# A change to a kernel

A Trainium2 kernel in raw Bass. Each change is traced through the code before it is run; then its result is given, and at the end why.

## The inputs

From the reference program:

~~~python
kernel_name = 'mk_xattn_ffn_d1_seqx_r8_c6ff44'
~~~

The reference program's inputs, by name, type and shape:

~~~text
x: float32 [64, 64, 128]
ctx_1024: float32 [64, 64, 128]
mask_1x1xSxS2_bk1: bool [1, 1, 64, 64]
mask_BxS2_bf0: bool [64, 64]
L0_xattn_Wq: float32 [128, 128]
L0_xattn_bq: float32 [128]
L0_xattn_Wk: float32 [128, 128]
L0_xattn_bk: float32 [128]
L0_xattn_Wv: float32 [128, 128]
L0_xattn_bv: float32 [128]
L0_ffn_w1: float32 [512, 128]
L0_ffn_b1: float32 [512]
L0_ffn_w2: float32 [128, 512]
L0_ffn_b2: float32 [128]
~~~

## The kernel

This version passes the check below. Parts that the changes do not touch are left out, as marked.

~~~python
from contextlib import ExitStack
import concourse.bass as bass
from concourse import mybir
ALU = mybir.AluOpType
ACT = mybir.ActivationFunctionType
F32 = mybir.dt.float32
F16 = mybir.dt.float16
F8 = mybir.dt.float8e4
U8 = mybir.dt.uint8
AX_X = mybir.AxisListType.X
B, S, D, H, HD = 64, 64, 128, 16, 8
FF = 4 * D
HALF = 4
GB = 2 * HALF
GT = GB * S
NG = B // GB
TERMS = 3
# ... lines 18 to 22 left out
STACK_IN = 16 * 6
VC = HD + 1
def constant_rows():
    import numpy as np
    out = np.zeros((2, 128 - ROW_MAX, HALF, 2, S), np.float16)
    for half in range(2):
# ... lines 29 to 31 left out
        for p in range(S):
            out[0, ROW_MASK - ROW_MAX + p, :, half, p] = MASKED
            out[1, ROW_MASK - ROW_MAX + p, :, half, p] = 2 * MASKED
    return out.reshape(2, 128 - ROW_MAX, 2 * HALF * S)
def xattn_ffn(nc, x, ctx_in, mask_q, mask_t, key_mask, wq, bq, wk, bk, wv, bv, w1, b1, w2, b2,
              ident, ident16, diag_rows, out):
    with ExitStack() as stack:
        def sb(name, shape, dt):
            return stack.enter_context(nc.sbuf_tensor(name, shape, dt))
        def psum(name, shape, dt):
# ... lines 42 to 49 stand in the diff
        id16_sb = sb("id16_sb", [128, 128], F16)
        wq_sb, wk_sb, wv_sb = (sb(n, [128, D], F32) for n in ("wq_sb", "wk_sb", "wv_sb"))
        bq_sb, bk_sb = (sb(n, [128, 1], F32) for n in ("bq_sb", "bk_sb"))
        bv_sb = sb("bv_sb", [128, D], F32)
        w1_sb = sb("w1_sb", [128, FF], F32)
        b1_sb = sb("b1_sb", [128, 4], F32)
        w2_sb = sb("w2_sb", [128, 4, D], F32)
        w2_q = sb("w2_q", [128, 4, D], F8)
        b2_sb = sb("b2_sb", [1, D], F32)
        b2_q = sb("b2_q", [1, 4, D], F16)
# ... lines 60 to 63 left out
        x_all = sb("x_all", [128, NG * HALF, D], F32)
        y_sb = sb("y_sb", [128, HALF, D], F32)
        ctx_sb = sb("ctx_sb", [128, HALF, D], F32)
        stats = [sb(f"stats{n}", [128, HALF, 6], F32) for n in range(2)]
        mean_var = [sb(f"mean_var{n}", [128, HALF, 2], F32) for n in range(2)]
        var_eps = [sb(f"var_eps{n}", [128, HALF], F32) for n in range(2)]
        minus_half = sb("minus_half", [128, HALF], F32)
        rstd = [sb(f"rstd{n}", [128, HALF], F32) for n in range(2)]
        normed = [sb(f"normed{n}", [128, HALF, D], F32) for n in range(2)]
# ... lines 73 to 79 stand in the diff
        q_diag = sb("q_diag", [128, H, HALF, 2, S], F16)
        k_diag = sb("k_diag", [128, H, HALF, 2, S], F16)
        row_max = sb("row_max", [128, HALF, H], F32)
# ... lines 83 to 90 stand in the diff
        attn = sb("attn", [128, HALF, 2, 8 * HD], F32)
        h_q = sb("h_q", [128, 4, GT], F8)
        ffn16 = sb("ffn16", [128, HALF, D], F16)
        ps_s1 = psum("ps_s1", [128, 2, 512], F32)
        ps_s2 = psum("ps_s2", [128, 2, 512], F32)
        ps_pv = psum("ps_pv", [128, 2, 512], F32)
        ps_a = psum("ps_a", [128, 512], F32)
        ps_c = psum("ps_c", [128, 512], F32)
# ... lines 99 to 106 left out
        rstd_done = [sem("rstd_done0"), sem("rstd_done1")]
        normed_done = [sem("normed_done0"), sem("normed_done1")]
        ctx_t_ps, ctx_t_ready = sem("ctx_t_ps"), sem("ctx_t_ready")
        normed_t_ps = [sem("normed_t_ps0"), sem("normed_t_ps1")]
        normed_t_ready = [sem("normed_t_ready0"), sem("normed_t_ready1")]
        k_ps, k_hi_ready, k_lo_ready = sem("k_ps"), sem("k_hi_ready"), sem("k_lo_ready")
        q_ps, q_hi_ready, q_lo_ready = sem("q_ps"), sem("q_hi_ready"), sem("q_lo_ready")
        v_ps, v32_ready, v_hi_ready, v_ready = sem("v_ps"), sem("v32_ready"), sem("v_hi_ready"), sem("v_ready")
        k_stored, q_stored = sem("k_stored"), sem("q_stored")
        s1_in, s2_in, max_rows_in, max_rows_stored = (
            sem("s1_in"), sem("s2_in"), sem("max_rows_in"), sem("max_rows_stored"))
        s1_ps, max_done, neg_hi_done, neg_lo_done = sem("s1_ps"), sem("max_done"), sem("neg_hi_done"), sem("neg_lo_done")
        max_t_ps, max_rows_ready = sem("max_t_ps"), sem("max_rows_ready")
        s2_ps, exp_done, p_hi_done, p_lo_done = sem("s2_ps"), sem("exp_done"), sem("p_hi_done"), sem("p_lo_done")
        pv_ps, sum_done, inv_done, attn_q_done = sem("pv_ps"), sem("sum_done"), sem("inv_done"), sem("attn_q_done")
        attn_in, x1_done = sem("attn_in"), sem("x1_done")
        f1_ps, h_done, f2_ps, ffn16_done, y_done, y_out = (
            sem("f1_ps"), sem("h_done"), sem("f2_ps"), sem("ffn16_done"), sem("y_done"), sem("y_out"))
        passed_sp, passed_act, passed_pool, passed_dve = (
            sem("passed_sp"), sem("passed_act"), sem("passed_pool"), sem("passed_dve"))
        def later(i):
            return not isinstance(i, int) or i >= 0
        def token_tiles(ap, g, half):
            rows = ap.rearrange("(n j) s d -> s n j d", j=HALF)
            return rows[:, bass.ds(2 * g + half, 1)]
        def part(t, half):
            return t[half * S:(half + 1) * S]
        block = stack.enter_context(nc.Block())
        @block.sync
        def _(sp):
            def load(dst, src, signal):
                sp.dma_start(dst, src).then_inc(signal, 16)
            def load_x(g, signal):
                for half in range(2):
                    load(x_all[half * S:(half + 1) * S, bass.ds(g * HALF, HALF), :].unsqueeze(1), token_tiles(x, g, half), signal)
            def load_ctx(g):
                if later(g - 1):
                    sp.wait_ge(ctx_t_ps, g)
                for half in range(2):
                    load(part(ctx_sb, half).unsqueeze(1), token_tiles(ctx_in, g, half), ctx_loaded)
            def store_parts(g, scratch, hi, lo, hi_ready, lo_ready, order, stored):
# ... lines 148 to 154 stand in the diff
                    [2, H, HALF * S])
            def km_diag(g):
                return km_scratch[1].rearrange("(g j) s -> g (j s)", j=GB)[bass.ds(g, 1)].unsqueeze(1).broadcast_to(
                    [1, H, GT])
# ... lines 159 to 166 stand in the diff
                if later(g - 1):
                    sp.wait_ge(s1_ps, 8 * g)
                sp.sem_inc(passed_sp, 1)
                sp.wait_ge(q_stored, 48 * (g + 1))
                sp.wait_ge(k_stored, 48 * (g + 1))
                load_stacks(g, k_flat, q_diag, k_scratch, q_scratch, s1_in)
            def load_s2(g):
# ... lines 174 to 187 stand in the diff
                load(q_flat[ROW_MAX:ROW_MAX + 4], max_scratch.rearrange("n p h t -> (n p) h t"), max_rows_in)
            def regroup_attention(g):
                sp.wait_ge(attn_q_done, 4 * (g + 1))
                if later(g - 1):
                    sp.wait_ge(x1_done, g)
                for head_half in range(2):
                    for half in range(2):
                        load(part(attn, half)[:, :, head_half],
                             part(attn_q, head_half)[:, half].rearrange("p j h d -> p j (h d)"), attn_in)
            def store_y(g):
                sp.wait_ge(y_done, g + 1)
                for half in range(2):
                    load(token_tiles(out, g, half), part(y_sb, half).unsqueeze(1), y_out)
# ... lines 201 to 207 left out
            for g in range(1, NG):
                load_x(g, x_rest_in)
            sp.wait_ge(q_zeroed, 1)
            sp.wait_ge(k_zeroed, 1)
            for n, diag in enumerate((q_diag, k_diag)):
                load(diag[ROW_MAX:128].rearrange("p h j n s -> p h (j n s)"),
                     diag_rows[n].unsqueeze(1).broadcast_to([128 - ROW_MAX, H, GT]), consts_in)
            sp.wait_ge(km_ready, 1)
            load(km_scratch.rearrange("o b s -> b o s"), km16[:], km_stored)
# ... lines 217 to 247 stand in the diff
            nc.gpsimd.dma_start(mask_sb[ROW_MASK:128, 0], mask_q).then_inc(masks_in, 16)
            nc.gpsimd.dma_start(mask_sb[ROW_MASK:128, 1], mask_t).then_inc(masks_in, 16)
# ... lines 250 to 355 stand in the diff
                if later(g - 1):
                    dve.wait_ge(rstd_done[n], g)
                dve.sem_inc(passed_dve, 1)
                for j in range(HALF):
                    nc.vector.bn_stats(stats[n][:, j], x_all[:, bass.ds(g * HALF + j, 1), :].rearrange("p a d -> p (a d)")).then_inc(bn_done[n], 1)
                dve.wait_ge(bn_done[n], HALF * (g + 1))
                dve.sem_inc(passed_dve, 1)
                for j in range(HALF):
                    nc.vector.bn_aggr(mean_var[n][:, j], stats[n][:, j]).then_inc(mv_done[n], 1)
                dve.wait_ge(mv_done[n], HALF * (g + 1))
                nc.vector.tensor_scalar(var_eps[n][:], mean_var[n][:, :, 1], EPS, None, ALU.add).then_inc(var_done[n], 1)
            def norm_apply(g, n):
                dve.wait_ge(rstd_done[n], g + 1)
                if later(g - 1):
                    dve.wait_ge(normed_t_ps[n], g)
                for j in range(HALF):
                    nc.vector.tensor_scalar(normed[n][:, j], x_all[:, bass.ds(g * HALF + j, 1), :].rearrange("p a d -> p (a d)"),
                                            mean_var[n][:, j, 0:1], rstd[n][:, j:j + 1], ALU.subtract,
                                            ALU.mult).then_inc(normed_done[n], 1)
            def low_part(g, low, ready, bias, high, hi_ready, stored):
                dve.wait_ge(hi_ready, g + 1)
                if later(g - 1):
                    dve.wait_ge(stored, 48 * g)
                nc.vector.scalar_tensor_tensor(out=low[:], in0=ps_a[:], scalar=bias[:, 0:1], in1=high[:],
# ... lines 380 to 404 stand in the diff
                                        ps_s1[:, n % 2].rearrange("p (h k) -> p h k", h=8), AX_X,
                                        ALU.max).then_inc(max_done, 1)
            def negate_maxima(i):
                dve.wait_ge(max_done, 8 * (i + 1))
                if later(i - 1):
                    dve.wait_ge(max_t_ps, i)
                nc.vector.tensor_scalar(neg_max[:, :, 0], row_max[:], -1.0 / MAX_SCALE, None, ALU.mult).then_inc(neg_hi_done, 1)
# ... lines 412 to 424 stand in the diff
                for head_half in range(2):
                    nc.vector.tensor_scalar(part(p_sum, head_half), part(products, head_half)[:, :, :, :, head_half, HD],
                                            1e-30, None, ALU.max).then_inc(sum_done, 1)
                dve.wait_ge(sum_done, 4 * i + 2 * pair + 2)
                nc.vector.reciprocal(p_inv[:], p_sum[:]).then_inc(inv_done, 1)
                dve.wait_ge(inv_done, 2 * i + pair + 1)
                for head_half in range(2):
# ... lines 432 to 437 left out
                    ins.then_inc(attn_q_done, 1)
            def residual(i):
                dve.wait_ge(attn_in, 64 * (i + 1))
                xs = x_all[:, bass.ds(i * HALF, HALF), :]
                nc.vector.tensor_tensor(xs, xs, attn[:].rearrange("p j m c -> p j (m c)"), ALU.add).then_inc(x1_done, 1)
                dve.wait_ge(x1_done, i + 1)
                norm_stats(i, 1)
            def add_ffn(i):
                dve.wait_ge(ffn16_done, i + 1)
                if later(i - 1):
                    dve.wait_ge(y_out, 32 * i)
                nc.vector.tensor_tensor(y_sb[:], x_all[:, bass.ds(i * HALF, HALF), :], ffn16[:], ALU.add).then_inc(y_done, 1)
            nc.vector.memset(q_diag[:].rearrange("p h j n s -> p (h j n s)"), 0.0).then_inc(q_zeroed, 1)
            nc.vector.memset(k_flat[32:64].rearrange("p h t -> p (h t)"), MASKED).then_inc(mask_rows_set, 1)
            nc.vector.memset(q_flat[32:64].rearrange("p h t -> p (h t)"), 2 * MASKED).then_inc(mask_rows_set, 1)
# ... lines 453 to 455 left out
            for n, flat in enumerate((k_flat, q_flat)):
                nc.vector.tensor_scalar(flat[ROW_MASK:128].rearrange("p h (j s) -> p (h j) s", s=S),
                                        mask_sb[ROW_MASK:128, n].unsqueeze(1).broadcast_to([S, H * HALF, S]),
# ... lines 459 to 510 stand in the diff
                return t[:].rearrange("p (j n s) -> p n j s", j=HALF, n=2)
            def context(g):
# ... lines 513 to 523 stand in the diff
                pe.wait_ge(k_lo_ready, g + 1)
                pe.wait_ge(k_hi_ready, g + 1)
                for j in range(HALF):
                    last = nc.tensor.matmul(ps_a[:, j * 128:(j + 1) * 128], ctx_t[:, j * 128:(j + 1) * 128], wv_sb[:],
                                            start=True, stop=True)
                last.then_inc(v_ps, 1)
            def transpose_normed(g, n, ps):
                pe.wait_ge(normed_done[n], HALF * (g + 1))
# ... lines 532 to 540 stand in the diff
                j = n // 2
                if n == 0:
                    pe.wait_ge(s1_in, STACK_IN * (i + 1))
                if later(i - 1) or n >= 2:
                    pe.wait_ge(max_done, 8 * i + n - 1)
                for h in range(8):
                    head = 8 * (n % 2) + h
                    last = nc.tensor.matmul(ps_s1[:, n % 2, h * S:(h + 1) * S], q_diag[:, head, j].rearrange("p n s -> p (n s)"),
                                            k_flat[:, head, j * S:(j + 1) * S], start=True, stop=True)
# ... lines 550 to 596 stand in the diff
                                 skip_group_check=True)
                for j in range(HALF):
                    for c in range(4):
                        last = nc.tensor.matmul(ps_c[:, j * D:(j + 1) * D], h_q[:, c, j * 128:(j + 1) * 128], w2_q[:, c],
# ... lines 601 to 651 stand in the diff
    from concourse.bass_utils import run_bass_kernel_spmd
    def by_feature_of_head(w):
        return w.reshape(H, HD, -1).transpose(1, 0, 2).reshape(D, -1)
    a = {k: np.asarray(v) for k, v in inputs.items()}
    mask = a["mask_1x1xSxS2_bk1"].reshape(S, S)
# ... lines 657 to 685 left out
~~~

## The check

Each version is built for the chip and then run in the instruction-level simulator with its race detector on. The run must end, and the outputs must be finite and agree with the reference within bounds. A version can fail by a data race, a semaphore race, a deadlock, NaN or inf, wrong values, a read of memory that it has not written, or a refusal by the build. The simulator fills memory that was never written with NaN and refuses most reads of bytes that still belong to an earlier tile.

## Change 1, to the kernel above

~~~diff
--- before.py
+++ after.py
@@ -42,8 +42,8 @@
             return stack.enter_context(nc.psum_tensor(name, shape, dt))
         def sem(name):
             return stack.enter_context(nc.semaphore(name))
-        q_scratch = nc.dram_tensor("q_scratch", [2, TERMS * HD, H, HALF * S], F16, kind="Internal").ap()
-        k_scratch = nc.dram_tensor("k_scratch", [2, TERMS * HD, H, HALF * S], F16, kind="Internal").ap()
+        q_scratch = nc.dram_tensor("q_scratch", [NG, 2, TERMS * HD, H, HALF * S], F16, kind="Internal").ap()
+        k_scratch = nc.dram_tensor("k_scratch", [NG, 2, TERMS * HD, H, HALF * S], F16, kind="Internal").ap()
         km_scratch = nc.dram_tensor("km_scratch", [2, B, S], F16, kind="Internal").ap()
         max_scratch = nc.dram_tensor("max_scratch", [2, 2, H, HALF * S], F16, kind="Internal").ap()
         id_sb = sb("id_sb", [128, 128], F32)
@@ -73,7 +73,7 @@
         ctx_t = sb("ctx_t", [128, GT], F32)
         normed_t = [sb(f"normed_t{n}", [128, GT], F32) for n in range(2)]
         q_hi, q_lo, k_hi, k_lo = (sb(n, [128, GT], F16) for n in ("q_hi", "q_lo", "k_hi", "k_lo"))
-        v32 = sb("v32", [128, HALF, D], F32)
+        v32 = sb("v32", [128, NG * HALF, D], F32)
         v_diag = sb("v_diag", [128, 2, HALF, 2, H, VC], F16)
         q_flat = sb("q_flat", [128, H, HALF * S], F16)
         k_flat = sb("k_flat", [128, H, HALF * S], F16)
@@ -83,8 +83,8 @@
         neg_max = sb("neg_max", [128, HALF, 2, H], F16)
         max_rows = sb("max_rows", [2 * H, 2, HALF, S], F16)
         p32 = sb("p32", [128, 2, 512], F32)
-        p_hi = sb("p_hi", [128, 2, 2, 512], F16)
-        p_lo = sb("p_lo", [128, 2, 2, 512], F16)
+        p_hi = sb("p_hi", [128, 4, 512], F16)
+        p_lo = sb("p_lo", [128, 4, 512], F16)
         p_sum = sb("p_sum", [128, 2, 8, 2], F32)
         p_inv = sb("p_inv", [128, 2, 8, 2], F32)
         attn_q = sb("attn_q", [128, 2, HALF, 8, HD], F32)
@@ -148,7 +148,7 @@
                 sp.wait_ge(hi_ready, g + 1)
                 sp.wait_ge(lo_ready, g + 1)
                 for t, which in enumerate(order):
-                    load(scratch[:, t * HD:(t + 1) * HD].rearrange("n d h t -> (d h) n t"),
+                    load(scratch[bass.ds(g, 1), :, t * HD:(t + 1) * HD].rearrange("g n d h t -> (g d h) n t"),
                          (hi, lo)[which][:].rearrange("p (n t) -> p n t", n=2), stored)
             def km_flat(g):
                 return km_scratch[0].rearrange("(n j) s -> n (j s)", j=HALF)[bass.ds(2 * g, 2)].unsqueeze(1).broadcast_to(
@@ -159,8 +159,9 @@
             def load_stacks(g, flat, diag, flat_scratch, diag_scratch, signal):
                 for half in range(2):
                     rows = slice(half * KR, (half + 1) * KR)
-                    load(flat[rows], flat_scratch[half], signal)
-                    load(diag[rows, :, :, half], diag_scratch[half].rearrange("p h (j s) -> p h j s", j=HALF), signal)
+                    load(flat[rows], flat_scratch[bass.ds(g, 1), half].rearrange("g p h t -> (g p) h t"), signal)
+                    load(diag[rows, :, :, half],
+                         diag_scratch[bass.ds(g, 1), half].rearrange("g p h (j s) -> (g p) h j s", j=HALF), signal)
                 load(flat[ROW_KM:ROW_KM + 2], km_flat(g), signal)
                 load(diag[ROW_KM_DIAG:ROW_KM_DIAG + 1].rearrange("p h j n s -> p h (j n s)"), km_diag(g), signal)
             def load_s1(g):
@@ -174,14 +175,15 @@
                 if later(g - 1):
                     sp.wait_ge(s2_ps, 8 * g)
                 load_stacks(g, q_flat, k_diag, q_scratch, k_scratch, s2_in)
-            def store_kq(g):
-                if later(g - 1):
-                    sp.wait_ge(s1_in, STACK_IN * g)
-                    sp.wait_ge(s2_in, STACK_IN * g)
+            def store_k(g):
                 store_parts(g, k_scratch, k_hi, k_lo, k_hi_ready, k_lo_ready, (0, 1, 0), k_stored)
+            def store_q(g):
                 store_parts(g, q_scratch, q_hi, q_lo, q_hi_ready, q_lo_ready, (0, 0, 1), q_stored)
             def load_max_rows(g):
                 sp.wait_ge(max_rows_ready, g + 1)
+                sp.sem_inc(passed_sp, 1)
+                if later(g - 1):
+                    sp.wait_ge(max_rows_in, 16 * g)
                 load(max_scratch.rearrange("n p h t -> (p h) n t"), max_rows[:].rearrange("p n j s -> p n (j s)"),
                      max_rows_stored)
                 sp.wait_ge(max_rows_stored, 16 * (g + 1))
@@ -217,31 +219,29 @@
             sp.wait_ge(km_stored, 16)
             sp.wait_ge(consts_in, 32)
             sp.wait_ge(mask_rows_set, 4)
-            load_ctx(1)
-            store_kq(0)
-            load_s1(0)
-            load_s2(0)
-            def step(i, has_a, has_b, has_c, more):
-                if has_a:
-                    if more:
-                        load_ctx(i + 2)
-                    store_kq(i + 1)
-                    load_s1(i + 1)
-                if has_b:
-                    load_max_rows(i)
-                if has_c:
-                    store_y(i - 1)
-                if has_a:
+            def step(i, has_a, has_m, has_b, has_c):
+                if has_a and not (isinstance(i, int) and i == -2):
+                    load_ctx(i + 2)
+                if has_m:
                     load_s2(i + 1)
+                    load_max_rows(i + 1)
                 if has_b:
                     regroup_attention(i)
-            step(0, True, True, False, True)
+                if has_a:
+                    store_k(i + 2)
+                    store_q(i + 2)
+                    load_s1(i + 2)
+                if has_c:
+                    store_y(i - 1)
+            step(-2, True, False, False, False)
+            step(-1, True, True, False, False)
+            step(0, True, True, True, False)
             step(1, True, True, True, True)
             with sp.Fori(2, NG - 2) as i:
                 step(i, True, True, True, True)
-            step(NG - 2, True, True, True, False)
-            step(NG - 1, False, True, True, False)
-            step(NG, False, False, True, False)
+            step(NG - 2, False, True, True, True)
+            step(NG - 1, False, False, True, True)
+            step(NG, False, False, False, True)
             sp.wait_ge(y_out, 32 * NG)
         @block.gpsimd
         def _(pool):
@@ -250,106 +250,116 @@
             nc.gpsimd.dma_start(km_u8[:], key_mask).then_inc(masks_in, 16)
             nc.gpsimd.memset(k_diag[:].rearrange("p h j n s -> p (h j n s)"), 0.0).then_inc(k_zeroed, 1)
             nc.gpsimd.memset(v_diag[:].rearrange("p t j n h c -> p (t j n h c)"), 0.0).then_inc(v_zeroed, 1)
-            def split_p(i):
-                for j in range(HALF):
-                    for c in range(2):
-                        n = 2 * j + c
-                        pool.wait_ge(exp_done, 8 * i + n + 1)
-                        if later(i - 1) or j >= 2:
-                            pool.wait_ge(pv_ps, 4 * i + j - 1)
-                        pool.sem_inc(passed_pool, 1)
-                        nc.gpsimd.tensor_copy(p_hi[:, j % 2, c], p32[:, c]).then_inc(p_hi_done, 1)
+            def split_v(g):
+                pool.wait_ge(v32_ready, g + 1)
+                if later(g - 1):
+                    pool.wait_ge(pv_ps, 8 * g)
+                src = v32[:, bass.ds(HALF * g, HALF)].rearrange("p j (h d) -> p j h d", h=H)
+                for half in range(2):
+                    pool.sem_inc(passed_pool, 1)
+                    nc.gpsimd.tensor_copy(part(v_diag, half)[:, 0, :, half, :, 0:HD], part(src, half)).then_inc(v_hi_ready, 1)
+                    pool.wait_ge(v_hi_ready, 2 * g + half + 1)
+                for half in range(2):
+                    pool.sem_inc(passed_pool, 1)
+                    nc.gpsimd.tensor_tensor(part(v_diag, half)[:, 1, :, half, :, 0:HD], part(src, half),
+                                            part(v_diag, half)[:, 0, :, half, :, 0:HD], ALU.subtract).then_inc(v_ready, 1)
+                    pool.wait_ge(v_ready, 2 * g + half + 1)
             def inverse_deviation(g, n):
                 pool.wait_ge(var_done[n], g + 1)
                 if later(g - 1):
                     pool.wait_ge(normed_done[n], HALF * g)
                 nc.gpsimd.tensor_tensor(rstd[n][:], var_eps[n][:], minus_half[:], ALU.pow).then_inc(rstd_done[n], 1)
+                pool.wait_ge(rstd_done[n], g + 1)
             nc.gpsimd.memset(minus_half[:], -0.5).then_inc(half_set, 1)
             pool.wait_ge(half_set, 1)
-            inverse_deviation(0, 0)
-            inverse_deviation(1, 0)
-            def step(i, has_b, has_c, more):
+            def step(i, has_a, has_m, has_b, has_c):
                 if has_c:
                     inverse_deviation(i - 1, 1)
-                if more:
+                if has_a:
                     inverse_deviation(i + 2, 0)
-                if has_b:
-                    split_p(i)
-            step(0, True, False, True)
-            step(1, True, True, True)
+                if has_m:
+                    split_v(i + 1)
+            step(-2, True, False, False, False)
+            step(-1, True, True, False, False)
+            step(0, True, True, True, False)
+            step(1, True, True, True, True)
             with pool.Fori(2, NG - 2) as i:
-                step(i, True, True, True)
-            step(NG - 2, True, True, False)
-            step(NG - 1, True, True, False)
-            step(NG, False, True, False)
+                step(i, True, True, True, True)
+            step(NG - 2, False, True, True, True)
+            step(NG - 1, False, False, True, True)
+            step(NG, False, False, False, True)
         @block.scalar
         def _(act):
-            def evacuate_a(i):
-                act.wait_ge(ctx_t_ps, i + 1)
+            def context_out(g):
+                act.wait_ge(ctx_t_ps, g + 1)
                 nc.scalar.copy(ctx_t[:], ps_a[:]).then_inc(ctx_t_ready, 1)
-                act.wait_ge(k_ps, i + 1)
-                if later(i - 1):
-                    act.wait_ge(k_stored, 48 * i)
-                nc.scalar.activation(k_hi[:], ps_a[:], ACT.Identity, bias=bk_sb[:, 0:1]).then_inc(k_hi_ready, 1)
-                act.wait_ge(normed_t_ps[0], i + 1)
-                nc.scalar.copy(normed_t[0][:], ps_a[:]).then_inc(normed_t_ready[0], 1)
-                act.wait_ge(q_ps, i + 1)
-                if later(i - 1):
-                    act.wait_ge(q_stored, 48 * i)
-                nc.scalar.activation(q_hi[:], ps_a[:], ACT.Identity, bias=bq_sb[:, 0:1]).then_inc(q_hi_ready, 1)
-            def max_rows_out(i):
-                act.wait_ge(max_t_ps, i + 1)
-                if later(i - 1):
-                    act.wait_ge(max_rows_stored, 16 * i)
+            def high_part(g, high, ready, bias, product, stored):
+                act.wait_ge(product, g + 1)
+                if later(g - 1):
+                    act.wait_ge(stored, 48 * g)
+                nc.scalar.activation(high[:], ps_a[:], ACT.Identity, bias=bias[:, 0:1]).then_inc(ready, 1)
+            def normed_out(g, n, ps):
+                act.wait_ge(normed_t_ps[n], g + 1)
+                nc.scalar.copy(normed_t[n][:], ps[:]).then_inc(normed_t_ready[n], 1)
+            def max_rows_out(g):
+                act.wait_ge(max_t_ps, g + 1)
+                if later(g - 1):
+                    act.wait_ge(max_rows_stored, 16 * g)
                 nc.scalar.copy(max_rows[:].rearrange("p n j s -> p j n s"),
-                               ps_c[0:2 * H].bitcast(F16)[:, 0:GT].rearrange("p (j n s) -> p j n s", j=HALF, n=2)).then_inc(max_rows_ready, 1)
-            def ffn_up(i):
-                act.wait_ge(normed_t_ps[1], i + 1)
-                nc.scalar.copy(normed_t[1][:], ps_c[:]).then_inc(normed_t_ready[1], 1)
-                for c in range(4):
-                    act.wait_ge(f1_ps, 4 * i + c + 1)
-                    if later(i - 1):
-                        act.wait_ge(f2_ps, i)
-                    act.sem_inc(passed_act, 1)
-                    src = (ps_c, ps_a)[c % 2]
-                    nc.scalar.activation(h_q[:, c], src[:], ACT.Relu, bias=b1_sb[:, c:c + 1], saturate=False).then_inc(h_done, 1)
-            def ffn_down(i):
-                act.wait_ge(f2_ps, i + 1)
-                if later(i - 1):
-                    act.wait_ge(y_done, i)
+                               ps_c[0:2 * H].bitcast(F16)[:, 0:GT].rearrange("p (j n s) -> p j n s", j=HALF, n=2)
+                               ).then_inc(max_rows_ready, 1)
+            def hidden(g, c):
+                act.wait_ge(f1_ps, 4 * g + c + 1)
+                if c == 0 and later(g - 1):
+                    act.wait_ge(f2_ps, g)
+                act.sem_inc(passed_act, 1)
+                nc.scalar.activation(h_q[:, c], ps_c[:], ACT.Relu, bias=b1_sb[:, c:c + 1], saturate=False).then_inc(h_done, 1)
+            def ffn_out(g):
+                act.wait_ge(f2_ps, g + 1)
+                if later(g - 1):
+                    act.wait_ge(y_done, g)
                 nc.scalar.copy(ffn16[:].rearrange("p j d -> p (j d)"), ps_c[:]).then_inc(ffn16_done, 1)
-            def exponentials(i, j):
-                for c in range(2):
-                    n = 2 * j + c
-                    act.wait_ge(s2_ps, 8 * i + n + 1)
-                    if later(i - 1) or j >= 1:
-                        act.wait_ge(p_hi_done, 8 * i + n - 1)
-                        act.wait_ge(p_lo_done, 8 * i + n - 1)
-                    nc.scalar.activation(p32[:, c], ps_s2[:, c], ACT.Exp, scale=HD ** -0.5).then_inc(exp_done, 1)
+            def exponentials(g, n):
+                act.wait_ge(s2_ps, 8 * g + n + 1)
+                if later(g - 1) or n >= 4:
+                    act.wait_ge(pv_ps, 8 * g + n - 3)
+                nc.scalar.activation(p_hi[:, n % 4], ps_s2[:, n % 2], ACT.Exp, scale=HD ** -0.5).then_inc(p_hi_done, 1)
+                if later(g - 1) or n >= 2:
+                    act.wait_ge(p_lo_done, 8 * g + n - 1)
+                nc.scalar.activation(p32[:, n % 2], ps_s2[:, n % 2], ACT.Exp, scale=HD ** -0.5).then_inc(exp_done, 1)
             act.wait_ge(weights_in, 16 * 12)
-            evacuate_a(0)
-            def step(i, has_a, has_b, has_c):
-                if has_a:
-                    evacuate_a(i + 1)
+            def step(i, has_a, has_m, has_b, has_c):
                 if has_b:
-                    max_rows_out(i)
-                if has_c:
-                    ffn_up(i - 1)
-                if has_b:
-                    exponentials(i, 0)
-                    exponentials(i, 1)
-                if has_c:
-                    ffn_down(i - 1)
-                if has_b:
-                    exponentials(i, 2)
-                    exponentials(i, 3)
-            step(0, True, True, False)
-            step(1, True, True, True)
+                    for n in range(8):
+                        exponentials(i, n)
+                if has_a:
+                    context_out(i + 2)
+                if has_m:
+                    max_rows_out(i + 1)
+                if has_a:
+                    high_part(i + 2, k_hi, k_hi_ready, bk_sb, k_ps, k_stored)
+                if has_c:
+                    normed_out(i - 1, 1, ps_c)
+                    hidden(i - 1, 0)
+                if has_a:
+                    normed_out(i + 2, 0, ps_a)
+                if has_c:
+                    hidden(i - 1, 1)
+                if has_a:
+                    high_part(i + 2, q_hi, q_hi_ready, bq_sb, q_ps, q_stored)
+                if has_c:
+                    hidden(i - 1, 2)
+                    hidden(i - 1, 3)
+                    ffn_out(i - 1)
+            step(-2, True, False, False, False)
+            step(-1, True, True, False, False)
+            step(0, True, True, True, False)
+            step(1, True, True, True, True)
             with act.Fori(2, NG - 2) as i:
-                step(i, True, True, True)
-            step(NG - 2, True, True, True)
-            step(NG - 1, False, True, True)
-            step(NG, False, False, True)
+                step(i, True, True, True, True)
+            step(NG - 2, False, True, True, True)
+            step(NG - 1, False, False, True, True)
+            step(NG, False, False, False, True)
         @block.vector
         def _(dve):
             def norm_stats(g, n):
@@ -380,25 +390,8 @@
                                                op0=ALU.add, op1=ALU.subtract).then_inc(ready, 1)
             def biased_v(g):
                 dve.wait_ge(v_ps, g + 1)
-                if later(g - 1):
-                    dve.wait_ge(v_ready, 2 * g)
-                nc.vector.tensor_tensor(v32[:], ps_a[:].rearrange("p (j d) -> p j d", j=HALF),
+                nc.vector.tensor_tensor(v32[:, bass.ds(HALF * g, HALF)], ps_a[:].rearrange("p (j d) -> p j d", j=HALF),
                                         bv_sb[:].unsqueeze(1).broadcast_to([128, HALF, D]), ALU.add).then_inc(v32_ready, 1)
-            def split_v(g):
-                dve.wait_ge(v32_ready, g + 1)
-                if later(g - 1):
-                    dve.wait_ge(pv_ps, HALF * g)
-                src = v32[:].rearrange("p j (h d) -> p j h d", h=H)
-                for half in range(2):
-                    nc.vector.tensor_copy(part(v_diag, half)[:, 0, :, half, :, 0:HD], part(src, half)).then_inc(v_hi_ready, 1)
-                dve.wait_ge(v_hi_ready, 2 * (g + 1))
-                for half in range(2):
-                    nc.vector.tensor_tensor(part(v_diag, half)[:, 1, :, half, :, 0:HD], part(src, half),
-                                            part(v_diag, half)[:, 0, :, half, :, 0:HD], ALU.subtract).then_inc(v_ready, 1)
-            def stage_a(g):
-                low_part(g, k_lo, k_lo_ready, bk_sb, k_hi, k_hi_ready, k_stored)
-                biased_v(g)
-                low_part(g, q_lo, q_lo_ready, bq_sb, q_hi, q_hi_ready, q_stored)
             def maxima(i, n):
                 dve.wait_ge(s1_ps, 8 * i + n + 1)
                 nc.vector.tensor_reduce(row_max[:, n // 2, 8 * (n % 2):8 * (n % 2) + 8],
@@ -412,13 +405,13 @@
                 dve.wait_ge(neg_hi_done, i + 1)
                 nc.vector.scalar_tensor_tensor(out=neg_max[:, :, 1], in0=row_max[:], scalar=-1.0 / MAX_SCALE,
                                                in1=neg_max[:, :, 0], op0=ALU.mult, op1=ALU.subtract).then_inc(neg_lo_done, 1)
-            def low_p(i, j):
-                for c in range(2):
-                    n = 2 * j + c
-                    dve.wait_ge(p_hi_done, 8 * i + n + 1)
-                    nc.vector.tensor_tensor(p_lo[:, j % 2, c], p32[:, c], p_hi[:, j % 2, c], ALU.subtract).then_inc(p_lo_done, 1)
+            def low_p(i, n):
+                dve.wait_ge(exp_done, 8 * i + n + 1)
+                if later(i - 1) or n >= 4:
+                    dve.wait_ge(pv_ps, 8 * i + n - 3)
+                nc.vector.tensor_tensor(p_lo[:, n % 4], p32[:, n % 2], p_hi[:, n % 4], ALU.subtract).then_inc(p_lo_done, 1)
             def attention_out(i, pair):
-                dve.wait_ge(pv_ps, HALF * i + 2 * pair + 2)
+                dve.wait_ge(pv_ps, 8 * i + 4 * pair + 4)
                 if pair == 0 and later(i - 1):
                     dve.wait_ge(attn_in, 64 * i)
                 products = ps_pv[:, :, 0:8 * 4 * VC].rearrange("p j (h n m c) -> p j h n m c", h=8, n=2, m=2)
@@ -459,52 +452,50 @@
                                         -MASKED, None, ALU.mult).then_inc(mask_rows_set, 1)
             dve.wait_ge(weights_in, 16 * 12)
             dve.wait_ge(x_in, 32)
-            norm_stats(0, 0)
-            norm_apply(0, 0)
             nc.vector.tensor_scalar(w2_q[:], w2_sb[:], 1.0, None, ALU.mult, saturate=False).then_inc(w2_ready, 1)
             nc.vector.tensor_copy(b2_q[:], b2_sb[:].unsqueeze(1).broadcast_to([1, 4, D])).then_inc(w2_ready, 1)
             dve.wait_ge(v_zeroed, 1)
             for half in range(2):
                 nc.vector.memset(part(v_diag, half)[:, 0, :, half, :, HD], 1.0).then_inc(w2_ready, 1)
-            stage_a(0)
-            split_v(0)
+            def step(i, has_a, has_m, has_b, has_c):
+                for n in range(8):
+                    if has_m:
+                        maxima(i + 1, n)
+                    if has_b and n >= 1:
+                        low_p(i, n - 1)
+                    if has_c and n == 0:
+                        residual(i - 1)
+                    if has_a and n == 1:
+                        norm_stats(i + 2, 0)
+                    if has_c and n == 3:
+                        norm_apply(i - 1, 1)
+                    if has_a and n == 4:
+                        norm_apply(i + 2, 0)
+                    if has_b and n == 6:
+                        attention_out(i, 0)
+                if has_m:
+                    negate_maxima(i + 1)
+                if has_b:
+                    low_p(i, 7)
+                if has_a:
+                    low_part(i + 2, k_lo, k_lo_ready, bk_sb, k_hi, k_hi_ready, k_stored)
+                if has_b:
+                    attention_out(i, 1)
+                if has_a:
+                    biased_v(i + 2)
+                    low_part(i + 2, q_lo, q_lo_ready, bq_sb, q_hi, q_hi_ready, q_stored)
+                if has_c:
+                    add_ffn(i - 1)
+            step(-2, True, False, False, False)
             dve.wait_ge(x_rest_in, 32 * (NG - 1))
-            norm_stats(1, 0)
-            norm_apply(1, 0)
-            def step(i, has_a, has_b, has_c, more):
-                if has_c:
-                    residual(i - 1)
-                if more:
-                    norm_stats(i + 2, 0)
-                if has_b:
-                    for n in range(8):
-                        maxima(i, n)
-                    negate_maxima(i)
-                if has_c:
-                    norm_apply(i - 1, 1)
-                if has_a:
-                    stage_a(i + 1)
-                if more:
-                    norm_apply(i + 2, 0)
-                if has_b:
-                    low_p(i, 0)
-                    low_p(i, 1)
-                    attention_out(i, 0)
-                    low_p(i, 2)
-                if has_c:
-                    add_ffn(i - 1)
-                if has_b:
-                    low_p(i, 3)
-                    attention_out(i, 1)
-                if has_a:
-                    split_v(i + 1)
-            step(0, True, True, False, True)
+            step(-1, True, True, False, False)
+            step(0, True, True, True, False)
             step(1, True, True, True, True)
             with dve.Fori(2, NG - 2) as i:
                 step(i, True, True, True, True)
-            step(NG - 2, True, True, True, False)
-            step(NG - 1, False, True, True, False)
-            step(NG, False, False, True, False)
+            step(NG - 2, False, True, True, True)
+            step(NG - 1, False, False, True, True)
+            step(NG, False, False, False, True)
         @block.tensor
         def _(pe):
             def tiles_by_half(t):
@@ -513,11 +504,10 @@
                 pe.wait_ge(ctx_loaded, 32 * (g + 1))
                 if later(g - 1):
                     pe.wait_ge(q_lo_ready, g)
-                if later(g - 3):
-                    pe.wait_ge(h_done, 4 * (g - 2))
                 for j in range(HALF):
                     last = nc.tensor.transpose(ps_a[:, j * 128:(j + 1) * 128], ctx_sb[:, j], id_sb[:])
                 last.then_inc(ctx_t_ps, 1)
+            def keys(g):
                 pe.wait_ge(ctx_t_ready, g + 1)
                 nc.tensor.matmul(ps_a[:], wk_sb[:], tiles_by_half(ctx_t), start=True, stop=True).then_inc(k_ps, 1)
             def values(g):
@@ -532,9 +522,10 @@
                 for j in range(HALF):
                     last = nc.tensor.transpose(ps[:, j * 128:(j + 1) * 128], normed[n][:, j], id_sb[:])
                 last.then_inc(normed_t_ps[n], 1)
-            def queries(g):
+            def transpose_x(g):
                 pe.wait_ge(v32_ready, g + 1)
                 transpose_normed(g, 0, ps_a)
+            def queries(g):
                 pe.wait_ge(normed_t_ready[0], g + 1)
                 nc.tensor.matmul(ps_a[:], wq_sb[:], tiles_by_half(normed_t[0]), start=True, stop=True).then_inc(q_ps, 1)
             def scores_for_max(i, n):
@@ -550,47 +541,47 @@
                 last.then_inc(s1_ps, 1)
             def transpose_maxima(i):
                 pe.wait_ge(neg_lo_done, i + 1)
-                if later(i - 2):
-                    pe.wait_ge(ffn16_done, i - 1)
+                if later(i - 3):
+                    pe.wait_ge(ffn16_done, i - 2)
                 for j in range(HALF):
                     last = nc.tensor.transpose(ps_c[0:2 * H].bitcast(F16)[:, j * 128:(j + 1) * 128],
                                                neg_max[:, j].rearrange("p t h -> p (t h)"), id16_sb[:])
                 last.then_inc(max_t_ps, 1)
-            def scores(i, j):
-                if j == 0:
+            def scores(i, n):
+                j, c = n // 2, n % 2
+                if n == 0:
                     pe.wait_ge(s2_in, STACK_IN * (i + 1))
                     pe.wait_ge(max_rows_in, 16 * (i + 1))
-                for c in range(2):
-                    if later(i - 1) or j >= 1:
-                        pe.wait_ge(exp_done, 8 * i + 2 * j + c - 1)
-                    for n in range(8):
-                        head = 4 * c + n // 2 + 8 * (n % 2)
-                        last = nc.tensor.matmul(ps_s2[:, c, n * S:(n + 1) * S], k_diag[:, head, j].rearrange("p n s -> p (n s)"),
-                                                q_flat[:, head, j * S:(j + 1) * S], start=True, stop=True)
-                    last.then_inc(s2_ps, 1)
-            def weighted_values(i, j):
-                if j % 2 == 0 and (later(i - 1) or j >= 2):
-                    pe.wait_ge(attn_q_done, 4 * i + j)
-                for c in range(2):
-                    pe.wait_ge(p_hi_done, 8 * i + 2 * j + c + 1)
-                    pe.wait_ge(p_lo_done, 8 * i + 2 * j + c + 1)
-                    for n in range(4):
-                        h = 4 * c + n
-                        dst = ps_pv[:, j % 2, h * 4 * VC:(h + 1) * 4 * VC].rearrange("p (n m c) -> p n m c", n=2, m=2)
-                        for m, (p, v) in enumerate(((p_hi, 0), (p_hi, 1), (p_lo, 0))):
-                            last = nc.tensor.matmul(dst, p[:, j % 2, c, n * 128:(n + 1) * 128],
-                                                    v_diag[:, v, j, :, h::8], start=(h == 0 and m == 0), stop=(m == 2),
-                                                    skip_group_check=True)
+                if later(i - 1) or n >= 2:
+                    pe.wait_ge(exp_done, 8 * i + n - 1)
+                for m in range(8):
+                    head = 4 * c + m // 2 + 8 * (m % 2)
+                    last = nc.tensor.matmul(ps_s2[:, c, m * S:(m + 1) * S], k_diag[:, head, j].rearrange("p n s -> p (n s)"),
+                                            q_flat[:, head, j * S:(j + 1) * S], start=True, stop=True)
+                last.then_inc(s2_ps, 1)
+            def weighted_values(i, n):
+                j, c = n // 2, n % 2
+                if n == 0:
+                    pe.wait_ge(v_ready, 2 * (i + 1))
+                if n % 4 == 0 and (later(i - 1) or n >= 4):
+                    pe.wait_ge(attn_q_done, 4 * i + n // 2)
+                pe.wait_ge(p_hi_done, 8 * i + n + 1)
+                pe.wait_ge(p_lo_done, 8 * i + n + 1)
+                for m in range(4):
+                    h = 4 * c + m
+                    dst = ps_pv[:, j % 2, h * 4 * VC:(h + 1) * 4 * VC].rearrange("p (n m c) -> p n m c", n=2, m=2)
+                    for k, (p, v) in enumerate(((p_hi, 0), (p_hi, 1), (p_lo, 0))):
+                        last = nc.tensor.matmul(dst, p[:, n % 4, m * 128:(m + 1) * 128],
+                                                v_diag[:, v, j, :, h::8], start=(h == 0 and k == 0), stop=(k == 2),
+                                                skip_group_check=True)
                 last.then_inc(pv_ps, 1)
-            def ffn_up(i):
-                transpose_normed(i, 1, ps_c)
-                pe.wait_ge(normed_t_ready[1], i + 1)
-                for c in range(4):
-                    if c >= 2:
-                        pe.wait_ge(h_done, 4 * i + c - 1)
-                    dst = (ps_c, ps_a)[c % 2]
-                    nc.tensor.matmul(dst[:], w1_sb[:, c * 128:(c + 1) * 128], normed_t[1][:], start=True,
-                                     stop=True).then_inc(f1_ps, 1)
+            def ffn_up(i, c):
+                if c == 0:
+                    pe.wait_ge(normed_t_ready[1], i + 1)
+                else:
+                    pe.wait_ge(h_done, 4 * i + c)
+                nc.tensor.matmul(ps_c[:], w1_sb[:, c * 128:(c + 1) * 128], normed_t[1][:], start=True,
+                                 stop=True).then_inc(f1_ps, 1)
             def ffn_down(i):
                 pe.wait_ge(h_done, 4 * (i + 1))
                 nc.tensor.matmul(ps_c[:], ones16[:], b2_q[:].rearrange("p j d -> p (j d)"), start=True, stop=False,
@@ -601,51 +592,55 @@
                                                 start=False, stop=(c == 3), skip_group_check=True)
                 last.then_inc(f2_ps, 1)
             pe.wait_ge(weights_in, 16 * 12)
-            context(0)
-            values(0)
-            queries(0)
+            def step(i, has_a, has_m, has_b, has_c):
+                for n in range(8):
+                    if has_m:
+                        scores_for_max(i + 1, n)
+                    if has_b:
+                        scores(i, n)
+                        if n >= 3:
+                            weighted_values(i, n - 3)
+                if has_a:
+                    context(i + 2)
+                if has_b:
+                    weighted_values(i, 5)
+                if has_m:
+                    transpose_maxima(i + 1)
+                if has_a:
+                    keys(i + 2)
+                if has_b:
+                    weighted_values(i, 6)
+                    weighted_values(i, 7)
+                if has_m:
+                    pe.wait_ge(max_rows_ready, i + 2)
+                if has_c:
+                    transpose_normed(i - 1, 1, ps_c)
+                if has_a:
+                    values(i + 2)
+                if has_c:
+                    ffn_up(i - 1, 0)
+                if has_a:
+                    transpose_x(i + 2)
+                if has_c:
+                    ffn_up(i - 1, 1)
+                if has_a:
+                    queries(i + 2)
+                if has_c:
+                    ffn_up(i - 1, 2)
+                    ffn_up(i - 1, 3)
+                    ffn_down(i - 1)
+            step(-2, True, False, False, False)
             pe.wait_ge(consts_in, 32)
             pe.wait_ge(mask_rows_set, 4)
             pe.wait_ge(w2_ready, 5)
-            def step(i, has_a, has_b, has_c):
-                if has_b:
-                    for n in range(4):
-                        scores_for_max(i, n)
-                if has_a:
-                    context(i + 1)
-                if has_b:
-                    for n in range(4, 8):
-                        scores_for_max(i, n)
-                    transpose_maxima(i)
-                if has_a:
-                    values(i + 1)
-                    queries(i + 1)
-                if has_a:
-                    pe.wait_ge(q_lo_ready, i + 2)
-                if has_b:
-                    pe.wait_ge(max_rows_ready, i + 1)
-                if has_c:
-                    ffn_up(i - 1)
-                if has_b:
-                    pe.wait_ge(v_ready, 2 * (i + 1))
-                    scores(i, 0)
-                    scores(i, 1)
-                    weighted_values(i, 0)
-                if has_c:
-                    ffn_down(i - 1)
-                if has_b:
-                    scores(i, 2)
-                    weighted_values(i, 1)
-                    scores(i, 3)
-                    weighted_values(i, 2)
-                    weighted_values(i, 3)
-            step(0, True, True, False)
-            step(1, True, True, True)
+            step(-1, True, True, False, False)
+            step(0, True, True, True, False)
+            step(1, True, True, True, True)
             with pe.Fori(2, NG - 2) as i:
-                step(i, True, True, True)
-            step(NG - 2, True, True, True)
-            step(NG - 1, False, True, True)
-            step(NG, False, False, True)
+                step(i, True, True, True, True)
+            step(NG - 2, False, True, True, True)
+            step(NG - 1, False, False, True, True)
+            step(NG, False, False, False, True)
 def kernel(**inputs):
     import numpy as np
     import concourse.bacc as bacc
~~~

### Trace

1. Hunks in order.
   - Scratch: `q_scratch`, `k_scratch` gain a leading `NG` (8).
   - SBUF: `v32` grows from 4 to 32 rows; `p_hi`, `p_lo` become four slots of 512.
   - SP: stores and stack loads index group `g`; `store_kq` splits; `load_max_rows` gains a `max_rows_in` wait; the steps run from -2 to 8.
   - Pool: `split_p` goes, `split_v` arrives, and `inverse_deviation` gains a self-wait.
   - ACT: `exponentials` writes both `p_hi` and `p32`; the stages are reordered; `hidden` uses `ps_c` only.
   - DVE: `low_p` is per n, `biased_v` is indexed, the order is new.
   - PE: the `h_done` wait leaves `context`; `ffn_up` uses `ps_c` alone; scores and weighted values go per n; the order is new.

2. Scratch and SP. Do the removed waits on `s1_in` and `s2_in` expose a WAR? Each group now has its own DRAM region, written once by `store_k(g)`/`store_q(g)`. `load_s1(g)` waits `q_stored` and `k_stored` at 48*(g+1). `load_s2(i+1)` has no such wait, but `load_s1(i+1)` stands in SP step i-1 and passed it. Closed.
   Destinations: `load_s2(g)` waits `s2_ps` 8*g and `load_s1(g)` waits `s1_ps` 8*g, so neither stack is overwritten early. The same waits keep two groups' increments of `s1_in` or `s2_in` from mixing. `max_scratch` is rewritten only after `max_rows_in` 16*g.

3. Shapes. `scratch[bass.ds(g, 1), :, t*HD:(t+1)*HD]` is [1, 2, 8, 16, 256], and (g d h) is 1*8*16 = 128 rows. The group dim has size 1, with a stride that does not match its neighbour's. Whether the builder merges such a dim is not printed; a size-1 dim addresses nothing, so the access itself is right. `load_stacks` gives 24 rows, as before.
   `v32` adds 14336 bytes per partition; the large buffers (`x_all`, both diags, both flats, `v32`) come to about 80 KiB, and the rest printed is roughly 50 KiB, far below 208 KiB.

4. `ps_a`. The sequence per group is `context`, `keys`, `values`, `transpose_x`, `queries`. `context(g)` waits `q_lo_ready` g, and `low_part` itself waits `q_hi_ready`, so both readers are done. `keys` waits `ctx_t_ready`; `values` waits `k_lo_ready` and `k_hi_ready`; `transpose_x` waits `v32_ready`; `queries` waits `normed_t_ready[0]`. The removed `h_done` wait guarded the FFN's use of `ps_a`, which is gone.

5. `ps_c`. `transpose_maxima(i+1)` waits `ffn16_done` i-1, the last user in step i-1; at i=2 that is 1, `ffn_out(0)`. `pe.wait_ge(max_rows_ready, i + 2)` precedes `transpose_normed`.
   In step 7 `has_m` is False, so that `ffn16_done` wait is absent. Can `transpose_normed(6, 1, ps_c)` overwrite `ffn_out(5)`'s source? It waits `normed_done[1]` 28, raised by `norm_apply(6, 1)` in DVE step 7. DVE reached it only after `add_ffn(5)` at the end of step 6, which waits `ffn16_done` 6. Ordered; step 8 likewise by `add_ffn(6)`. Then `ffn_up(c)` waits `normed_t_ready[1]` or `h_done` 4i+c, and `ffn_down` all four.

6. Softmax buffers. At n=4, `exponentials` waits `pv_ps` 8g+1, so slot 0 of `p_hi` is consumed by `weighted_values` 0, which itself waited `p_lo_done`. `p32[:, n % 2]` waits `p_lo_done` 8g+n-1, the reader two back. `low_p` writes slot n%4 of `p_lo` after the same `pv_ps` value.
   `low_p` reads `p_hi` but waits only `exp_done`. Is the `p_hi` ACTIVATE complete by then? It precedes the p32 ACTIVATE on ACT. The Trainium skill's PSUM page calls the ScalarE queue strict FIFO and says engine-attached updates fire on completion; the later instruction's completion thus stands for the earlier. The same argument covers `scores`, which overwrites `ps_s2` on `exp_done` 8i+n-1. It is an inference from FIFO, the thinnest edge here.

7. `ps_pv`. n=0 waits `attn_q_done` 4i and n=4 waits 4i+2: both banks of a pair are free. `start` is set only for h=0, k=0; c=1 has h=4..7, whose columns are clear and are overwritten. The skill's zero-region rule permits this. `attention_out` waits `pv_ps` 8i+4 or 8i+8, matching eight increments per group.

8. `v_diag` on Pool. `split_v(g)` waits `v32_ready` g+1 and `pv_ps` 8*g, the last reader. Its subtract rereads the hi part after `v_hi_ready` 2g+1 and 2g+2. Against the zeroing memset on the same engine: DVE waits `v_zeroed` before its step, and `biased_v(0)` follows, so `v32_ready` carries the order. PE waits `v_ready` 2*(i+1) and, earlier, `w2_ready` 5 for the ones. All operands are SBUF, legal on Pool. `rstd` reuse waits `normed_done` 4g.

9. Deadlock, middle step i=3. PE n=0 needs `s1_in` for 4 and `s2_in`, `max_rows_in` for 3: SP step 2. At n=3 PE runs `weighted_values` 0, needing `low_p` 0 from DVE n=1. `exponentials` 4 needs `pv_ps` 8*3+1, given at n=3, before `scores` 6 needs `exp_done` 29. DVE n=6 runs `low_p` 5, which needs exponential 5 and so `weighted_values` 1 (PE n=4). Then `attention_out(3, 0)` needs `weighted_values` 3, at PE n=6; PE n=7 needs its `attn_q_done` 14. No cycle.

10. Tail of step 3. PE `context(5)`, values 5, `transpose_maxima(4)`, `keys(5)`; ACT matches with `context_out`, `max_rows_out`, `k_hi`. DVE negates, runs `low_p` 7, then `k_lo`, so values 6 and 7 proceed, then `attention_out(3, 1)`, `biased_v(5)`, `q_lo`. PE's `transpose_x(5)` follows `ffn_up(2, 0)`; ACT alternates `hidden` and `normed_out` in the same order. Pool runs both deviations before `split_v(4)`, so neither `norm_apply` is held by it. SP's `regroup_attention(3)` feeds `residual(3)` in step 4 only. `add_ffn(2)` needs `y_out` 64 from `store_y(1)` in SP step 2. Closed.

11. Ends. Step -2 runs only stage a; `load_ctx(0)` must lie in the omitted SP lines, since the old printed code also began at `load_ctx(1)`. DVE waits `x_in` before it and `x_rest_in` before step -1. PE waits the constants, masks and `w2_ready` before step -1. Step 6 has m, so `split_v(7)`, `load_s2(7)` and `load_max_rows(7)` exist; step 8 finishes group 7, and SP waits `y_out` 256.

12. No fault follows from the printed lines. The riskiest new access is `low_p`'s read of `p_hi`, closed by ACT's FIFO and `exp_done`; next come the size-1 rearranges at build. The forecast is that it passes.

Verdict before the run: it passes the check (chance of passing: 77 in 100).

### Result

The version passed the check.

## Why change 1 passed

A near version failed with a data race:

~~~text
RaceCondition: Serialization hazard (Pool instruction with Q7 core 4 reading SBUF partitions 64-79 then Pool instruction with Q7 core 0 reading SBUF partitions 64-79): the earlier instruction is Pool instruction #13 and engine Pool is only synchronized with Pool instructions through #12 when the current instruction issues; two Q7 cores both reading, or both writing, the same 16 SBUF partitions at the same time can corrupt data and hang the Pool engine (seen on trn2 hardware). Make the Pool engine wait for the earlier instruction's completion before it issues the current one.
Earlier instruction:
[cut]
~~~

From that version to this one:

~~~diff
--- before.py
+++ after.py
@@ -255,13 +255,14 @@
                 if later(g - 1):
                     pool.wait_ge(pv_ps, 8 * g)
-                pool.sem_inc(passed_pool, 1)
                 src = v32[:, bass.ds(HALF * g, HALF)].rearrange("p j (h d) -> p j h d", h=H)
                 for half in range(2):
+                    pool.sem_inc(passed_pool, 1)
                     nc.gpsimd.tensor_copy(part(v_diag, half)[:, 0, :, half, :, 0:HD], part(src, half)).then_inc(v_hi_ready, 1)
-                pool.wait_ge(v_hi_ready, 2 * (g + 1))
-                pool.sem_inc(passed_pool, 1)
+                    pool.wait_ge(v_hi_ready, 2 * g + half + 1)
                 for half in range(2):
+                    pool.sem_inc(passed_pool, 1)
                     nc.gpsimd.tensor_tensor(part(v_diag, half)[:, 1, :, half, :, 0:HD], part(src, half),
                                             part(v_diag, half)[:, 0, :, half, :, 0:HD], ALU.subtract).then_inc(v_ready, 1)
+                    pool.wait_ge(v_ready, 2 * g + half + 1)
             def inverse_deviation(g, n):
                 pool.wait_ge(var_done[n], g + 1)
@@ -269,4 +270,5 @@
                     pool.wait_ge(normed_done[n], HALF * g)
                 nc.gpsimd.tensor_tensor(rstd[n][:], var_eps[n][:], minus_half[:], ALU.pow).then_inc(rstd_done[n], 1)
+                pool.wait_ge(rstd_done[n], g + 1)
             nc.gpsimd.memset(minus_half[:], -0.5).then_inc(half_set, 1)
             pool.wait_ge(half_set, 1)
~~~

The weak place is Pool. `inverse_deviation` reads all 128 partitions of `var_eps` and `minus_half`, so Q7 core 4 reads partitions 64-79. `split_v` with `half` 1 starts at partition 64, so core 0 reads 64-79.

The rule comes from the message: two cores must not read the same 16 partitions at once, and Pool must wait for the earlier instruction's completion. The Trainium skill's GPSIMD page supports the ground for it: consecutive Pool instructions are no barrier between cores.

In the passing kernel, `pool.wait_ge(rstd_done[n], g + 1)` directly follows the `pow`. The near version lacked that line, and its message has core 4 first and core 0 second. The pair is not named. It is likely `inverse_deviation(1, 0)` followed by the first copy of `split_v(0)` with `half` 1, both in step -1. There `split_v` waits `v32_ready` 1, which depends on group 0's deviation and not on group 1's.

The opposite order, the `half` 1 subtract and then the next step's `inverse_deviation`, is closed by `pool.wait_ge(v_ready, 2 * g + half + 1)`. In the near version nothing in `var_done` covered that order; it was not run to a message.

On a chip. No chip run of this version is shown, and a pass in the simulator leaves that open.

The trace in hindsight. The forecast was right, but the risk that the near run exposed was never tested. Step 1 listed "a self-wait" in `inverse_deviation`, and step 8 treated Pool as memory ordering only: the zeroing, the reread of the hi part and the reuse of `rstd`. Two Q7 cores reading one 16-partition group was not raised.



The pass settles, for the build and the simulator, the size-1 group rearranges of step 3 and the ACT order in step 6, which was an inference. Step 11 rested on left-out SP lines for `load_ctx(0)`; step 3's "roughly 50 KiB" was an estimate.

To carry over. When work moves onto Pool with operands starting at partition 64 beside full-height Pool instructions, map the Q7 cores from each start partition and check for a completion wait between the two, in both orders, even if both only read.
